# A change to a kernel

A Trainium2 kernel in raw Bass for eight cores. Each change is traced through the code before it is run; then its result is given, and at the end why.

## The inputs

From the reference program:

~~~python
kernel_name = 'mk_seq_postln_d1_jaxref_2048_2db7cd'
def setup_inputs(seed: int = 0):
    np.random.seed(seed)
    _w = jnp.asarray
    def _L0_attn_setup():
        import jax, jax.numpy as jnp
        import numpy as np
        EMBED_DIM = 2048
        NUM_HEADS = 32
        HEAD_DIM = EMBED_DIM // NUM_HEADS
        BATCH = 2
        SEQ_LEN = 2048
        key = jax.random.key(seed)
        ks = jax.random.split(key, 5)
        scale = 1.0 / np.sqrt(EMBED_DIM)
        x = jax.random.normal(ks[0], (BATCH, SEQ_LEN, EMBED_DIM), dtype=jnp.float32)
        Wq = jax.random.normal(ks[1], (EMBED_DIM, EMBED_DIM), dtype=jnp.float32) * scale
        Wk = jax.random.normal(ks[2], (EMBED_DIM, EMBED_DIM), dtype=jnp.float32) * scale
        Wv = jax.random.normal(ks[3], (EMBED_DIM, EMBED_DIM), dtype=jnp.float32) * scale
        Wo = jax.random.normal(ks[4], (EMBED_DIM, EMBED_DIM), dtype=jnp.float32) * scale
        return {'x': x, 'Wq': Wq, 'Wk': Wk, 'Wv': Wv, 'Wo': Wo}
    _L0_attn_in = _L0_attn_setup()
    def _L0_ffn_setup():
        import jax, jax.numpy as jnp
        import numpy as np
        D_MODEL = 2048
        D_FF = 8192
        def absmean_quant(w):
            scale = jnp.mean(jnp.abs(w))
            mask = (jnp.abs(w) >= scale * 0.7).astype(w.dtype)
            return jnp.sign(w) * mask
        key = jax.random.key(seed)
        k_x, k_w1, k_w2 = jax.random.split(key, 3)
        x = jax.random.normal(k_x, (4, 4096, D_MODEL), dtype=jnp.float32)
        w1 = jax.random.normal(k_w1, (D_FF, D_MODEL), dtype=jnp.float32)
        b1 = jnp.zeros((D_FF,), dtype=jnp.float32)
        w2 = jax.random.normal(k_w2, (D_MODEL, D_FF), dtype=jnp.float32)
        b2 = jnp.zeros((D_MODEL,), dtype=jnp.float32)
        return {'x': x, 'w1': w1, 'b1': b1, 'w2': w2, 'b2': b2}
    _L0_ffn_in = _L0_ffn_setup()
    _d = {
        "L0_attn_x": _L0_attn_in["x"],
        "L0_attn_Wq": _L0_attn_in["Wq"],
        "L0_attn_Wk": _L0_attn_in["Wk"],
        "L0_attn_Wv": _L0_attn_in["Wv"],
        "L0_attn_Wo": _L0_attn_in["Wo"],
        "L0_ffn_w1": _L0_ffn_in["w1"],
        "L0_ffn_b1": _L0_ffn_in["b1"],
        "L0_ffn_w2": _L0_ffn_in["w2"],
        "L0_ffn_b2": _L0_ffn_in["b2"],
    }
    _x0 = _d["L0_attn_x"]
    _d["L0_attn_x"] = jax.random.normal(jax.random.fold_in(jax.random.key(seed), 1), (8, 2048, 2048), dtype=_x0.dtype)
    del _x0
    return _d
~~~

## The kernel

This version passes the check below. Parts that the changes do not touch are left out, as marked.

~~~python
import contextlib
import numpy as np
import concourse.bass as bass
import concourse.mybir as mybir
from concourse.bass_utils import run_bass_kernel_spmd
F32 = mybir.dt.float32
BF16 = mybir.dt.bfloat16
FP8 = mybir.dt.float8e4
AF = mybir.ActivationFunctionType
ALU = mybir.AluOpType
AX = mybir.AxisListType.X
P = 128
S = 2048
E = 2048
FF = 8192
NB = 16
NF = 64
NG = 32
H = 1024
KB = 1024
INV_N = float(2.0 ** -24)
C07 = float(np.float32(0.7))
ONE_DOWN = float(np.float32(1.0 - 2.0 ** -24))
INV_E = 1.0 / 2048.0
EPS = 1e-5
BASE = 16512
A_OFF = BASE
B_OFF = BASE + 64 * KB
C_OFF = BASE + 128 * KB
def build_nc():
    nc = bass.Bass("TRN2", target_bir_lowering=False)
    x_tm = nc.dram_tensor("x_tm", [S, E], F32, kind="ExternalInput")
    x_ft = nc.dram_tensor("x_ft", [NB * P, E], F32, kind="ExternalInput")
    wk_t = nc.dram_tensor("wk_t", [NB * P, E], F32, kind="ExternalInput")
    wq_t = nc.dram_tensor("wq_t", [NB * P, E], F32, kind="ExternalInput")
    wo_t = nc.dram_tensor("wo_t", [NB * P, E], F32, kind="ExternalInput")
    wv_t = nc.dram_tensor("wv_t", [NB * P, E], F32, kind="ExternalInput")
    w1_t = nc.dram_tensor("w1_t", [FF, E], F32, kind="ExternalInput")
    w2_t = nc.dram_tensor("w2_t", [FF, E], F32, kind="ExternalInput")
    b1_t = nc.dram_tensor("b1_t", [P, NF], F32, kind="ExternalInput")
    b2_d = nc.dram_tensor("b2", [E], F32, kind="ExternalInput")
    id_d = nc.dram_tensor("ident_in", [P, P], F32, kind="ExternalInput")
    y = nc.dram_tensor("y", [S, E], F32, kind="ExternalOutput")
    x2_h = nc.dram_tensor("x2_h", [S, E], F32, kind="Internal")
    h_c = nc.dram_tensor("h_c", [7 * 2 * P, NG * 512], BF16, kind="Internal")
    w2_c = nc.dram_tensor("w2_c", [7 * P, NG * H], FP8, kind="Internal")
    thr_h = nc.dram_tensor("thr_h", [2, P], F32, kind="Internal")
    def rows(t, blk):
        return bass.AP(t, blk * P * E, [[E, P], [1, E]])
    with contextlib.ExitStack() as st:
        sem = lambda name: st.enter_context(nc.semaphore(name))
        sems = lambda name, n: [sem("%s%d" % (name, i)) for i in range(n)]
        d_x = sems("d_x", 16)
        d_w = sems("d_w", 8)
        d_xf = sems("d_xf", 3)
        d_st = sems("d_st", 2)
        d_xr = sems("d_xr", 3)
        d_x2 = sems("d_x2", 3)
        d_q = sems("d_q", 2)
        d_ws = sems("d_ws", 2)
        d_hs = sems("d_hs", 2)
        d_ss = sem("d_ss")
        d_ha = sems("d_ha", 5)
        d_wb = sems("d_wb", 5)
        d_r2 = sems("d_r2", 4)
        d_y = sems("d_y", 8)
        d_id = sem("d_id")
        d_b1 = sem("d_b1")
        d_b2 = sem("d_b2")
        d_th = sem("d_th")
        t_g = sem("t_g"); t_gt = sem("t_gt"); t_t = sem("t_t"); t_s = sem("t_s")
        t_b = sem("t_b"); t_m = sem("t_m"); t_y = sem("t_y")
        t_xt = sem("t_xt"); t_h = sem("t_h"); t_p = sem("t_p"); t_f = sem("t_f")
        v_g = sem("v_g"); v_gt = sem("v_gt"); v_t = sem("v_t")
        v_nm = sem("v_nm"); v_p = sem("v_p"); v_b = sem("v_b"); v_m = sem("v_m")
# ... lines 76 to 82 left out
        g_t = sem("g_t"); g_b2 = sem("g_b2"); g_lo = sem("g_lo"); g_r = sem("g_r")
        at = lambda name, cols, dt, off: nc.alloc_sbuf_tensor_at(name, [P, cols], dt, offset=off)
        xa = at("xa", 32768, BF16, A_OFF)
        tt = at("tt", 32768, BF16, A_OFF)
        bm = at("bm", 32768, BF16, A_OFF)
        x2 = at("x2", 32768, BF16, A_OFF)
        gg = at("gg", 32768, BF16, B_OFF)
        pp = at("pp", 32768, BF16, B_OFF)
# ... lines 91 to 96 left out
        sb = [at("sb%d" % i, 2048, F32, C_OFF + (40 + 8 * i) * KB) for i in range(2)]
        qs = [at("qs%d" % i, 2048, F32, C_OFF + (40 + 8 * i) * KB) for i in range(2)]
        qn = [at("qn%d" % i, 2048, BF16, C_OFF + (40 + 8 * i) * KB) for i in range(2)]
        p32 = at("p32", 2048, F32, C_OFF + 56 * KB)
        xz = [at("xz%d" % i, 2048, F32, C_OFF + 8 * i * KB) for i in range(3)]
        xb = [at("xb%d" % i, 2048, BF16, C_OFF + (24 + 4 * i) * KB) for i in range(2)]
        pq = [[at("pq%d_%d" % (i, b), 2048, BF16, C_OFF + (o + 4 * b) * KB) for b in range(2)]
              for i, o in enumerate((56, 8))]
        psum = [[at("pqs%d_%d" % (i, b), 1024, BF16, C_OFF + (o + 8 + 2 * b) * KB) for b in range(3)]
                for i, o in enumerate((56, 8))]
        stg = [at("stg0", 7168, FP8, C_OFF + 70 * KB), at("stg1", 7168, FP8, C_OFF + 63 * KB)]
        hst = [at("hst0", 4096, BF16, C_OFF + 22 * KB), at("hst1", 4096, BF16, A_OFF + 16 * KB)]
        hss = at("hss", 3072, BF16, C_OFF + 30 * KB)
        ua = at("ua", 1024, F32, C_OFF + 36 * KB)
        ub = at("ub", 1024, F32, C_OFF)
        uc = at("uc", 1024, F32, C_OFF + 4 * KB)
        ud = at("ud", 1024, F32, A_OFF + 24 * KB)
        ha = [at("ha%d" % i, 4096, BF16, o) for i, o in enumerate(
            (C_OFF + 40 * KB, C_OFF + 56 * KB, A_OFF, A_OFF + 32 * KB, A_OFF + 48 * KB))]
        wb = [at("wb%d" % i, 8192, FP8, o) for i, o in enumerate(
            (C_OFF + 48 * KB, C_OFF + 22 * KB, A_OFF + 8 * KB, A_OFF + 40 * KB, A_OFF + 56 * KB))]
        xr = [at("xr%d" % i, 2048, F32, C_OFF + o * KB) for i, o in enumerate((0, 8, 30, 64))]
# ... lines 119 to 129 left out
        mx4 = at("mx4", 4, F32, sm + 64)
        mx1 = at("mx1", 1, F32, sm + 96)
        nm = at("nm", 2, F32, sm + 128)
        rs = at("rs", 2, F32, sm + 160)
        rc = at("rc", 1, F32, sm + 192)
# ... lines 135 to 143 left out
        mr = at("mr", 1, F32, sm + 576)
        tsum = at("tsum", 1, F32, sm + 608)
        ps = st.enter_context(nc.psum_tensor("ps", [P, 4096], F32))
        bank = lambda b: ps[:, b * 512:b * 512 + 512]
        tbank = lambda b: ps[:, b * 512:b * 512 + 512].bitcast(BF16)
        g_items = [(r, c, max(r * P, c * 512)) for r in range(2, NB) for c in range(r // 4, 4)]
        g_upto = lambda r: 8 + sum(1 for q in g_items if q[0] <= r)
        gt = [(r, lo, min(lo + 8, NB)) for r in range(NB - 1) for lo in range(r + 1, NB, 8)]
        gt_of = lambda r: [i for i, q in enumerate(gt) if q[0] == r]
        NGT = len(gt)
        m_tiles = lambda i: range(2 * i - 8, 2 * i - 6) if i >= 4 else ()
        y_tile = lambda s: 24 + s - 2 if 2 <= s < 10 else None
        qseq = [(2, j) for j in range(32)] + [(1, 0), (1, 1)]
        for g in range(NG):
            qseq += [(1, 2 * g + 2), (1, 2 * g + 3)] if g + 1 < NG else [(2, 62), (2, 63)]
            if 1 <= g < NG - 1:
                qseq.append((2, 31 + g))
        NQ = len(qseq)
        q_of = {q: i for i, q in enumerate(qseq)}
        w_buf = lambda p: p % 2 if p < 12 else 0
        w_out = lambda b, p: sum(1 for q in range(p + 1) if w_buf(q) == b)
        def w1_op(g, name, k):
            a, b, s = pq[g % 2][0], pq[g % 2][1], psum[g % 2]
            t, o = {"P1": (a, 0), "P2": (a, H), "P4": (b, H), "P7": (b, 0),
                    "P5": (s[0], 0), "P6": (s[1], 0), "P3": (s[2], 0)}[name]
            return t[:, o + k * P:o + k * P + P]
        def x2_op(name, k, c):
            t, o = {"P1": (x2, 0), "P2": (x2, 16384), "P3": (x2, 24576),
                    "P5": (xt[0], 0), "P6": (xt[1], 0), "P7": (xt[2], 0), "P4": (xt[3], 0)}[name]
            return t[:, o + k * H + c * 512:o + k * H + c * 512 + 512]
# ... lines 174 to 184 left out
        def y_row(hf, w, i):
            return 2 * (4 * hf + i) + w
        with nc.Block("all", no_gpsimd_drain=True) as blk:
            @blk.gpsimd
            def _(g):
                for s in range(NB):
                    g.dma_start(out=xa[:, s * E:s * E + E], in_=rows(x_tm, s)).then_inc(d_x[s], 16)
                g.dma_start(out=ident[:], in_=bass.AP(id_d, 0, [[P, P], [1, P]])).then_inc(d_id, 16)
                def wload(n):
                    src = (wk_t, wq_t, wo_t, wv_t)[n // 16]
                    g.dma_start(out=wr[n % 8][:], in_=rows(src, n % 16)).then_inc(d_w[n % 8], 16)
                def tsums(p):
                    b = w_buf(p)
                    q = lambda i: stg[b][:, i * H:i * H + H]
                    g.wait_ge(v_q, q_of[(2, 2 * p + 1)] + 1)
                    g.tensor_tensor(q(4), q(1), q(0), op=ALU.subtract, saturate=False).then_inc(g_t, 1)
                    g.wait_ge(g_t, 4 * p + 1)
                    g.tensor_tensor(q(5), q(3), q(4), op=ALU.subtract, saturate=False).then_inc(g_t, 1)
                    g.wait_ge(g_t, 4 * p + 2)
                    g.tensor_tensor(q(6), q(2), q(5), op=ALU.subtract, saturate=False).then_inc(g_t, 1)
                    g.tensor_tensor(q(1), q(3), q(1), op=ALU.subtract, saturate=False).then_inc(g_t, 1)
                    g.wait_ge(g_t, 4 * p + 4)
                    g.dma_start(out=bass.AP(w2_c, p * H, [[NG * H, P], [P * NG * H, 7], [1, H]]),
                                in_=stg[b][:]).then_inc(d_ws[b], 16)
                def xfload(s):
                    g.dma_start(out=xf[s % 3][:], in_=rows(x_ft, s)).then_inc(d_xf[s % 3], 16)
                for n in range(8):
                    wload(n)
                for n in range(8, 64):
                    o = n - 8
                    if o < 16:
                        g.wait_ge(t_t, 16 * (o // 4 + 1))
                    elif o < 32:
                        g.wait_ge(t_s, 4 * (o - 15))
                    elif o < 48:
                        g.wait_ge(t_b, 16 * ((o - 32) // 4 + 1))
                    else:
                        g.wait_ge(t_m, 4 * (o - 47))
                    if n == 56:
                        xfload(0)
                        xfload(1)
                    wload(n)
                    if n >= 56:
                        for j in m_tiles(n - 56):
                            if j % 2:
                                tsums(j // 2)
                for i in range(8, 16):
                    for j in m_tiles(i):
                        if j % 2:
                            tsums(j // 2)
                g.wait_ge(d_ws[1], 16 * w_out(1, 11))
                xfload(2)
                for s in range(NB):
                    if s + 3 < NB:
                        g.wait_ge(t_y, 4 * (s + 1))
                        xfload(s + 3)
                    g.wait_ge(v_z, s + 1)
                    g.dma_start(out=rows(x2_h, s), in_=xz[s % 3][:]).then_inc(d_x2[s % 3], 16)
                    j = y_tile(s)
                    if j is not None and j % 2:
                        tsums(j // 2)
                for p in range(16, NG):
                    tsums(p)
                g.wait_ge(d_b2, 16)
                for hf in range(2):
# ... lines 250 to 265 left out
            @blk.sync
            def _(sy):
                sy.dma_start(out=b1s[:], in_=bass.AP(b1_t, 0, [[NF, P], [1, NF]])).then_inc(d_b1, 16)
                def spread(k):
                    sy.wait_ge(v_acc, k + 1)
                    sy.dma_start(out=bass.AP(thr_h, k * P, [[1, P], [1, 1]]), in_=wacc[:, k:k + 1]
                                 ).then_inc(d_th, 16)
                    sy.wait_ge(d_th, 32 * k + 16)
                    sy.dma_start(out=tb[:], in_=bass.AP(thr_h, k * P, [[0, P], [1, P]])).then_inc(d_th, 16)
                sy.wait_ge(d_x[14], 16)
                for i in range(128):
                    if i >= 2:
                        sy.wait_ge(a_st, i - 1)
                    src = w2_t if i < 64 else w1_t
                    sy.dma_start(out=sb[i % 2][:], in_=rows(src, i % 64)).then_inc(d_st[i % 2], 16)
                    if i == 104:
                        spread(0)
                def xres(s):
                    sy.dma_start(out=xz[s % 3][:], in_=rows(x_tm, s)).then_inc(d_xr[s % 3], 16)
                def qload(q):
                    if q < NQ:
                        which, j = qseq[q]
                        if q >= 2:
                            sy.wait_ge(v_q, q - 1)
                        sy.dma_start(out=qs[q % 2][:], in_=rows(w1_t if which == 1 else w2_t, j)
                                     ).then_inc(d_q[q % 2], 16)
                sy.wait_ge(a_st, 128)
                qload(0)
                qload(1)
                for i in range(NB):
                    if i == 9:
                        spread(1)
                    for j in m_tiles(i):
                        qload(j + 2)
                    if i >= 10 and i % 2 == 0:
                        sy.wait_ge(t_m, 4 * i)
                        xres((i - 10) // 2)
                for s in range(NB):
                    if y_tile(s) is not None:
                        qload(y_tile(s) + 2)
                    if 13 <= s < 15:
                        qload(s + 21)
                    if s + 3 < NB:
                        sy.wait_ge(d_x2[s % 3], 16 * (s // 3 + 1))
                        xres(s + 3)
                for q in range(36, NQ):
                    qload(q)
                def pieces(m):
                    n, kg = m // 4, m % 4
                    hf, name = n // 7, f_order[n % 7]
                    if m == 0:
                        sy.wait_ge(v_q, NQ)
                    elif m == 1:
                        sy.wait_ge(t_h, 7 * (NG - 1))
                    elif m < 5:
                        sy.wait_ge(t_h, 7 * NG)
                    elif (m - 5) % 4 == 3:
                        sy.wait_ge(t_f, m - 4)
                    else:
                        sy.wait_ge(t_p, (m - 5) // 4 * 3 + (m - 5) % 4 + 1)
                    if n == 0:
                        for b in range(2):
                            sy.wait_ge(d_ws[b], 16 * w_out(b, 8 * kg + 7))
                        if m == 1:
                            sy.wait_ge(d_hs[0], 16 * 16)
                        for b in range(2):
                            sy.wait_ge(d_hs[b], 16 * (4 * kg + 4))
                        sy.wait_ge(d_ss, 16 * (8 * kg + 8))
                    sy.dma_start(out=wb[m % 5][:],
                                 in_=bass.AP(w2_c, wb_slot[name] * P * NG * H + kg * 8 * H,
                                             [[NG * H, P], [1, 8 * H]])).then_inc(d_wb[m % 5], 16)
                    sy.dma_start(out=ha[m % 5][:],
                                 in_=bass.AP(h_c, (ha_slot[name] * 2 + hf) * P * NG * 512 + kg * 8 * 512,
                                             [[NG * 512, P], [1, 8 * 512]])).then_inc(d_ha[m % 5], 16)
                def resid(r):
                    hf, w, i = r // 8, r // 4 % 2, r % 4
                    if r >= 4:
                        sy.wait_ge(g_r, r - 3)
                    sy.dma_start(out=xr[i][:], in_=rows(x2_h, y_row(hf, w, i))).then_inc(d_r2[i], 16)
                for m in range(56):
                    pieces(m)
                    if m == 4:
                        sy.wait_ge(d_hs[1], 16 * 16)
                        sy.wait_ge(a_h, 4 * NG)
                        for i in range(3):
                            sy.wait_ge(d_x2[i], 16 * (6 if i == 0 else 5))
                        sy.dma_start(out=b2b[:], in_=bass.AP(b2_d, 0, [[0, P], [1, E]])).then_inc(d_b2, 16)
                    for hf in range(2):
                        if 5 <= m - 28 * hf < 9:
# ... lines 355 to 361 left out
            def _(t):
# ... lines 363 to 440 left out
                def b_mms(n, k0, k1):
                    jc, f = n // 16, n % 16
                    for k in range(k0, k1):
                        w = 32 + 4 * jc + k // 4
                        if f == 0 and k % 4 == 0:
                            t.wait_ge(d_w[w % 8], 16 * (w // 8 + 1))
                        m = t.matmul(bank(n % 8), pp[:, k * E + f * P:k * E + f * P + P],
                                     wr[w % 8][:, (k % 4) * 512:(k % 4) * 512 + 512],
                                     start=(k == 0), stop=(k == NB - 1))
                    return m
# ... lines 451 to 455 left out
                for n in range(4):
                    b_mms(n, 15, 16).then_inc(t_b, 1)
                for n in range(4, 64):
                    if n < 8:
                        t.wait_ge(a_exp, 16)
                    else:
                        t.wait_ge(v_b, n - 7)
                    b_mms(n, 0, 16).then_inc(t_b, 1)
                for n in range(64):
                    i, jc = n // 4, n % 4
                    w = 48 + i
                    if n < 8:
                        t.wait_ge(v_b, max(57 + n, 16 * (jc + 1) if n < 4 else 0))
                    else:
                        t.wait_ge(v_m, n - 7)
# ... lines 471 to 477 left out
                def x2_transposes(s):
                    t.wait_ge(v_xb, s + 1)
                    if s >= 1:
                        t.wait_ge(a_xc, s)
                    for d in range(NB):
                        m = t.transpose(tbank(6 + d // 8)[:, (d % 8) * P:(d % 8) * P + P],
                                        xb[s % 2][:, d * P:d * P + P], ident[:])
                    m.then_inc(t_xt, 1)
# ... lines 486 to 504 left out
                def product(g, name, c):
                    for k in range(8):
                        m = t.matmul(bank(h_bank[name] + c), w1_op(g, name, k), x2_op(name, k, c),
                                     start=(k == 0), stop=(k == 7))
                    if c == 1:
                        m.then_inc(t_h, 1)
# ... lines 511 to 547 left out
                def f_mms(m, i, k0, k1, cs):
                    for k in range(k0, k1):
                        for c in cs:
                            mmi = t.matmul(bank(2 * i + c), ha[m % 5][:, k * 512 + i * P:k * 512 + i * P + P],
                                           wb[m % 5][:, k * H + c * 512:k * H + c * 512 + 512],
                                           start=(m % 4 == 0 and k == 0), stop=(m % 4 == 3 and k == 7))
                    return mmi
                def f_ready(m):
                    t.wait_ge(d_wb[m % 5], 16 * (m // 5 + 1))
                    t.wait_ge(d_ha[m % 5], 16 * (m // 5 + 1))
                for n in range(13):
                    for kg in range(4):
                        m = 4 * n + kg
                        f_ready(m)
                        for i in range(4):
                            if kg == 0:
                                if n > 0:
                                    t.wait_ge(v_f, 4 * (n - 1) + i + 1)
                                else:
                                    t.wait_ge(v_u, u_cnt(NG - 1, ("11", "U2", "21", "12")[i]))
                            last = f_mms(m, i, 0, 8, (0, 1))
                            if kg == 3 and i < 3:
                                last.then_inc(t_f, 1)
                        last.then_inc(t_f if kg == 3 else t_p, 1)
                for i in range(4):
                    t.wait_ge(v_f, 4 * 12 + i + 1)
# ... lines 574 to 585 left out
            def _(v):
                for i in range(8):
# ... lines 588 to 590 left out
                    v.tensor_copy(gg[:, r * E + lo:r * E + c * 512 + 512],
                                  bank(i)[:, lo - c * 512:512]).then_inc(v_g, 1)
                def g_back(r):
                    for i in gt_of(r):
                        _, lo, hi = gt[i]
                        v.wait_ge(t_gt, i + 1)
                        v.tensor_copy(bass.AP(gg, lo * E + r * P, [[32768, P], [E, hi - lo], [1, P]]),
                                      tbank(6 + i % 2)[:, 0:(hi - lo) * P]).then_inc(v_gt, 1)
                for i, (r, c, lo) in enumerate(g_items):
                    v.wait_ge(t_g, 9 + i)
                    v.tensor_copy(gg[:, r * E + lo:r * E + c * 512 + 512],
                                  bank(i % 6)[:, lo - c * 512:512]).then_inc(v_g, 1)
                    if c == 3:
                        g_back(r - 2)
                for n in range(64):
                    fc, i = n // 16, n % 16
                    v.wait_ge(t_t, n + 1)
                    v.tensor_copy(tt[:, i * E + fc * 512:i * E + fc * 512 + 512],
                                  bank(n % 6 if n < 16 else (n - 16) % 8)).then_inc(v_t, 1)
                    if n == 0:
                        g_back(NB - 2)
                for e in range(NB):
                    for c in range(4):
                        v.wait_ge(t_s, 4 * e + c + 1)
                        v.reduce_max(mx4[:, c:c + 1], bank(4 * (e % 2) + c), axis=AX)
                    v.drain()
                    v.reduce_max(mx1[:], mx4[:], axis=AX)
                    v.drain()
                    v.tensor_scalar(nm[:, e % 2:e % 2 + 1], mx1[:], -0.125, None, op0=ALU.mult
                                    ).then_inc(v_nm, 1)
                    v.wait_ge(a_exp, e + 1)
                    v.reciprocal(rc[:], rs[:, e % 2:e % 2 + 1])
                    v.drain()
                    v.tensor_scalar(pp[:, e * E:e * E + E], p32[:], rc[:], None, op0=ALU.mult
                                    ).then_inc(v_p, 1)
                def weight_sum(k):
                    v.wait_ge(a_st, 64 * k + 64)
                    v.reduce_sum(wacc[:, k:k + 1], sacc[:, 64 * k:64 * k + 64], axis=AX).then_inc(v_acc, 1)
                def threshold(k):
                    v.wait_ge(d_th, 32 * k + 32)
                    v.reduce_sum(tsum[:], tb[:], axis=AX)
                    v.drain()
                    v.tensor_scalar(thr[:, k:k + 1], tsum[:], INV_N, C07, op0=ALU.mult, op1=ALU.mult)
                    v.drain()
                    v.tensor_scalar(thr[:, 2 + k:3 + k], thr[:, k:k + 1], -1.0, None, op0=ALU.mult)
                    v.drain()
                weight_sum(0)
                for n in range(64):
                    jc, f = n // 16, n % 16
                    v.wait_ge(t_b, n + 1)
                    v.tensor_copy(bm[:, f * E + jc * 512:f * E + jc * 512 + 512], bank(n % 8)
                                  ).then_inc(v_b, 1)
                def quant(j):
                    q = q_of[(2, j)]
                    g, b = j // 2, j % 2
                    w = w_buf(g)
                    if b == 0 and w_out(w, g) > 1:
                        v.wait_ge(d_ws[w], 16 * (w_out(w, g) - 1))
                    dst = stg[w][:, b * 2 * H:b * 2 * H + 2 * H]
                    v.wait_ge(d_q[q % 2], 16 * (q // 2 + 1))
                    v.tensor_scalar(dst, qs[q % 2][:], thr[:, 2:3], None, op0=ALU.is_le, saturate=False)
                    v.drain()
                    v.scalar_tensor_tensor(dst, qs[q % 2][:], thr[:, 0:1], dst,
                                           op0=ALU.is_ge, op1=ALU.subtract, saturate=False).then_inc(v_q, 1)
                def w1_add(j):
                    q = q_of[(1, j)]
                    dst = pq[j // 2 % 2][j % 2][:]
                    v.wait_ge(a_sg, sg_cnt(q))
                    v.tensor_tensor(dst, dst, qn[q % 2][:], op=ALU.add).then_inc(v_q, 1)
                def w1_sums(g):
                    a, b, s = pq[g % 2][0], pq[g % 2][1], psum[g % 2]
                    v.wait_ge(v_q, q_of[(1, 2 * g + 1)] + 1)
                    if g == 0:
                        v.wait_ge(t_y, 60)
                    v.tensor_tensor(s[0][:], b[:, 0:H], b[:, H:2 * H], op=ALU.add)
                    v.drain()
                    v.tensor_tensor(s[1][:], s[0][:], a[:, 0:H], op=ALU.subtract)
                    v.drain()
                    v.tensor_tensor(s[2][:], a[:, H:2 * H], s[1][:], op=ALU.subtract)
                    v.drain()
                    v.tensor_tensor(b[:, 0:H], a[:, 0:H], b[:, 0:H], op=ALU.subtract).then_inc(v_s, 1)
                threshold(0)
                for i in range(NB):
                    for jc in range(4):
                        n = 4 * i + jc
                        v.wait_ge(t_m, n + 1)
                        v.tensor_copy(mm[:, i * E + jc * 512:i * E + jc * 512 + 512], bank(n % 8)
                                      ).then_inc(v_m, 1)
                    if i == 8:
                        weight_sum(1)
                    for j in m_tiles(i):
                        quant(j)
                threshold(1)
                v.tensor_scalar(edge[:, 0:1], thr[:, 1:2], ONE_DOWN, None, op0=ALU.mult)
                v.drain()
                v.tensor_scalar(edge[:, 1:2], edge[:, 0:1], -1.0, None, op0=ALU.mult).then_inc(v_th, 1)
                def moments():
                    v.tensor_tensor(s2t[:], ns1[:], ns1[:], op=ALU.mult)
                    v.drain()
                    v.scalar_tensor_tensor(vt[:], sq1[:], 2048.0, s2t[:],
                                           op0=ALU.mult, op1=ALU.subtract)
                    v.drain()
                    v.tensor_scalar(ve[:], vt[:], INV_E * INV_E, EPS, op0=ALU.mult, op1=ALU.add)
                    v.drain()
# ... lines 695 to 751 left out
                def hsums(i):
                    h = lambda k: hst[i % 2][:, k * H:k * H + H]
                    s = lambda k: hss[:, k * H:k * H + H]
                    v.wait_ge(a_h, 4 * i + 4)
                    if i >= 1:
                        v.wait_ge(d_ss, 16 * i)
                    v.tensor_tensor(s(0), h(1), h(3), op=ALU.add)
                    v.drain()
                    v.tensor_tensor(s(1), s(0), h(0), op=ALU.subtract)
                    v.tensor_tensor(h(1), h(0), h(1), op=ALU.subtract)
                    v.drain()
                    v.tensor_tensor(s(2), h(2), s(1), op=ALU.subtract).then_inc(v_hs, 1)
                for g in range(NG):
# ... lines 765 to 772 left out
                    v.tensor_tensor(ub[:], two(h_bank["P6"]), ua[:], op=ALU.add).then_inc(v_u, 1)
                    if g + 1 < NG:
                        w1_add(2 * g + 2)
                    else:
                        quant(62)
                    v.wait_ge(t_h, h_cnt(g, "P7"))
                    v.wait_ge(v_u, u_cnt(g, "U2"))
                    v.tensor_tensor(uc[:], two(h_bank["P7"]), ub[:], op=ALU.add).then_inc(v_u, 1)
                    if g + 1 < NG:
                        w1_add(2 * g + 3)
                    v.wait_ge(t_h, h_cnt(g, "P5"))
# ... lines 784 to 788 left out
                    v.tensor_tensor(ua[:], two(h_bank["P2"]), ua[:], op=ALU.add).then_inc(v_u, 1)
                    if g + 1 < NG:
                        w1_sums(g + 1)
                    if 1 <= g < NG - 1:
                        quant(31 + g)
                    elif g == NG - 1:
                        quant(63)
                    v.wait_ge(t_h, h_cnt(g, "P4"))
                    v.wait_ge(v_u, u_cnt(g, "22"))
                    v.tensor_tensor(uc[:], two(h_bank["P4"]), uc[:], op=ALU.add).then_inc(v_u, 1)
                    v.wait_ge(t_h, h_cnt(g, "P3"))
                    v.wait_ge(v_u, u_cnt(g, "U4"))
                    v.tensor_tensor(ub[:], two(h_bank["P3"]), ub[:], op=ALU.add).then_inc(v_u, 1)
                hsums(NG - 1)
                def add_to(dst, src, acc, i, cols=(0, H)):
                    lo, hi = cols
                    return v.scalar_tensor_tensor(dst[:, lo:hi], ps[:, 2 * i * 512 + lo % H:2 * i * 512 + lo % H + hi - lo],
                                                  0.0, src[:, lo:hi], op0=ALU.add, op1=ALU.add, accum_out=acc)
# ... lines 807 to 878 left out
            def _(a):
                def stat(i):
                    a.wait_ge(d_st[i % 2], 16 * (i // 2 + 1))
                    a.activation(sb[i % 2][:], sb[i % 2][:], AF.Abs, accum_out=sacc[:, i:i + 1]
                                 ).then_inc(a_st, 1)
                for i in range(44):
                    stat(i)
                for e in range(NB):
                    stat(44 + 2 * e)
                    a.wait_ge(v_nm, e + 1)
                    if e >= 1:
                        a.wait_ge(v_p, e)
                    a.activation(p32[:], ps[:, 2048 * (e % 2):2048 * (e % 2) + 2048], AF.Exp,
                                 bias=nm[:, e % 2:e % 2 + 1], scale=0.125,
                                 accum_out=rs[:, e % 2:e % 2 + 1]).then_inc(a_exp, 1)
                    stat(45 + 2 * e)
                for i in range(76, 128):
                    stat(i)
                def x2_copy(s):
                    a.wait_ge(t_xt, s + 1)
                    a.copy(bass.AP(x2, s % 2 * 8192 + s // 2 * P, [[32768, P], [16384, 2], [H, 8], [1, P]]),
                           ps[:, 3072:4096].bitcast(BF16).rearrange("p (a b c) -> p a b c", a=2, b=8)
                           ).then_inc(a_xc, 1)
                def w1_signs(j):
                    q = q_of[(1, j)]
                    g, b = j // 2, j % 2
                    if b == 0:
                        if g == 0:
                            a.wait_ge(v_th, 1)
                            a.wait_ge(d_ws[1], 16 * w_out(1, 11))
                        elif g == 1:
                            a.wait_ge(d_x2[1], 16 * 5)
                            a.wait_ge(d_x2[2], 16 * 5)
                        else:
                            a.wait_ge(t_h, 7 * (g - 1))
                    a.wait_ge(d_q[q % 2], 16 * (q // 2 + 1))
                    a.activation(pq[g % 2][b][:], qs[q % 2][:], AF.Sign, bias=edge[:, 1:2], scale=ONE_DOWN)
                    a.activation(qn[q % 2][:], qs[q % 2][:], AF.Sign, bias=edge[:, 0:1], scale=ONE_DOWN
                                 ).then_inc(a_sg, 1)
                for s in range(NB):
# ... lines 919 to 928 left out
                    a.activation(rstd[:], rec[:], AF.Sqrt).then_inc(a_rs, 1)
                    if s >= 1:
                        x2_copy(s - 1)
                    if s in (12, 13):
                        w1_signs(s - 12)
                def hstore(g):
                    a.wait_ge(v_hs, g + 1)
                    a.dma_start(out=bass.AP(h_c, g * 512, [[NG * 512, P], [P * NG * 512, 8], [1, 512]]),
                                in_=hst[g % 2][:]).then_inc(d_hs[g % 2], 16)
                    a.dma_start(out=bass.AP(h_c, 8 * P * NG * 512 + g * 512,
                                            [[NG * 512, P], [P * NG * 512, 6], [1, 512]]),
                                in_=hss[:]).then_inc(d_ss, 16)
                a.wait_ge(d_b1, 16)
                def gelu(g, name):
                    h = hst[g % 2]
                    b1c = b1s[:, 2 * g + int(name[0]) - 1:2 * g + int(name[0])]
                    slot = {"11": 0, "12": 1, "21": 2, "22": 3}[name]
                    a.wait_ge(v_u, u_cnt(g, name))
                    src = {"11": ua, "22": ud, "21": uc, "12": ub}[name][:]
                    a.activation(h[:, slot * H:slot * H + H], src, AF.Gelu, bias=b1c, scale=0.5).then_inc(a_h, 1)
                for g in range(NG):
# ... lines 950 to 954 left out
                        x2_copy(NB - 1)
                    if g + 1 < NG:
                        w1_signs(2 * g + 2)
                        w1_signs(2 * g + 3)
                    if g == 0:
                        a.wait_ge(d_x2[2], 16 * 5)
                    elif g == 1:
                        a.wait_ge(v_xt, 8)
                    else:
                        a.wait_ge(d_hs[g % 2], 16 * (g // 2))
                    for name in ("22", "11", "21", "12"):
                        gelu(g, name)
                        if name == "22" and g >= 1:
                            hstore(g - 1)
                hstore(NG - 1)
                for o in range(NB):
                    hf, w, i = o // 8, 1 - o // 4 % 2, o % 4
# ... lines 972 to 1005 left out
_NC_CACHE = {}
def _get_nc():
    if "nc" not in _NC_CACHE:
        _NC_CACHE["nc"] = build_nc()
    return _NC_CACHE["nc"]
# ... lines 1011 to 1016 left out
    def col_blocks(w):
        return f32(w.reshape(16, P, -1, P).transpose(2, 1, 0, 3)).reshape(-1, E)
    def col_chunks(w):
        return f32(w.reshape(4, 4, P, 4, 512).transpose(3, 0, 2, 1, 4)).reshape(-1, E)
# ... lines 1021 to 1031 left out
~~~

## The check

Each version is built for the chip and then run in the instruction-level simulator with its race detector on. The run must end, and the outputs must be finite and agree with the reference within bounds. A version can fail by a data race, a semaphore race, a deadlock, NaN or inf, wrong values, a read of memory that it has not written, or a refusal by the build. The simulator fills memory that was never written with NaN and refuses most reads of bytes that still belong to an earlier tile.

## Change 1, to the kernel above

~~~diff
--- before.py
+++ after.py
@@ -57,7 +57,7 @@
         d_xr = sems("d_xr", 3)
         d_x2 = sems("d_x2", 3)
         d_q = sems("d_q", 2)
-        d_ws = sems("d_ws", 2)
+        d_ws = sems("d_ws", 3)
         d_hs = sems("d_hs", 2)
         d_ss = sem("d_ss")
         d_ha = sems("d_ha", 5)
@@ -104,7 +104,7 @@
               for i, o in enumerate((56, 8))]
         psum = [[at("pqs%d_%d" % (i, b), 1024, BF16, C_OFF + (o + 8 + 2 * b) * KB) for b in range(3)]
                 for i, o in enumerate((56, 8))]
-        stg = [at("stg0", 7168, FP8, C_OFF + 70 * KB), at("stg1", 7168, FP8, C_OFF + 63 * KB)]
+        stg = [at("stg%d" % i, 7168, FP8, C_OFF + o * KB) for i, o in enumerate((70, 63, 56))]
         hst = [at("hst0", 4096, BF16, C_OFF + 22 * KB), at("hst1", 4096, BF16, A_OFF + 16 * KB)]
         hss = at("hss", 3072, BF16, C_OFF + 30 * KB)
         ua = at("ua", 1024, F32, C_OFF + 36 * KB)
@@ -151,16 +151,20 @@
         gt = [(r, lo, min(lo + 8, NB)) for r in range(NB - 1) for lo in range(r + 1, NB, 8)]
         gt_of = lambda r: [i for i, q in enumerate(gt) if q[0] == r]
         NGT = len(gt)
-        m_tiles = lambda i: range(2 * i - 8, 2 * i - 6) if i >= 4 else ()
-        y_tile = lambda s: 24 + s - 2 if 2 <= s < 10 else None
-        qseq = [(2, j) for j in range(32)] + [(1, 0), (1, 1)]
+        EARLY = 62
+        b_at = (56, 60)
+        m_tile = lambda i, half: 2 + 2 * i + half
+        y_tile = lambda s: 34 + s - 2 if 2 <= s < 10 else None
+        h_tile = lambda g: 41 + g if 1 <= g < 23 else None
+        qseq = [(2, j) for j in range(42)] + [(1, 0), (1, 1)]
         for g in range(NG):
-            qseq += [(1, 2 * g + 2), (1, 2 * g + 3)] if g + 1 < NG else [(2, 62), (2, 63)]
-            if 1 <= g < NG - 1:
-                qseq.append((2, 31 + g))
+            if g + 1 < NG:
+                qseq += [(1, 2 * g + 2), (1, 2 * g + 3)]
+            if h_tile(g) is not None:
+                qseq.append((2, h_tile(g)))
         NQ = len(qseq)
         q_of = {q: i for i, q in enumerate(qseq)}
-        w_buf = lambda p: p % 2 if p < 12 else 0
+        w_buf = lambda p: (0, 2, 1)[(16 - p) % 3] if p <= 16 else 2 * (p % 2) if p <= 20 else 0
         w_out = lambda b, p: sum(1 for q in range(p + 1) if w_buf(q) == b)
         def w1_op(g, name, k):
             a, b, s = pq[g % 2][0], pq[g % 2][1], psum[g % 2]
@@ -203,9 +207,10 @@
                     g.wait_ge(g_t, 4 * p + 2)
                     g.tensor_tensor(q(6), q(2), q(5), op=ALU.subtract, saturate=False).then_inc(g_t, 1)
                     g.tensor_tensor(q(1), q(3), q(1), op=ALU.subtract, saturate=False).then_inc(g_t, 1)
-                    g.wait_ge(g_t, 4 * p + 4)
-                    g.dma_start(out=bass.AP(w2_c, p * H, [[NG * H, P], [P * NG * H, 7], [1, H]]),
-                                in_=stg[b][:]).then_inc(d_ws[b], 16)
+                    if p >= 21:
+                        g.wait_ge(g_t, 4 * p + 4)
+                        g.dma_start(out=bass.AP(w2_c, p * H, [[NG * H, P], [P * NG * H, 7], [1, H]]),
+                                    in_=stg[b][:]).then_inc(d_ws[b], 16)
                 def xfload(s):
                     g.dma_start(out=xf[s % 3][:], in_=rows(x_ft, s)).then_inc(d_xf[s % 3], 16)
                 for n in range(8):
@@ -224,16 +229,15 @@
                         xfload(0)
                         xfload(1)
                     wload(n)
+                    if n == 55:
+                        tsums(0)
                     if n >= 56:
-                        for j in m_tiles(n - 56):
-                            if j % 2:
-                                tsums(j // 2)
-                for i in range(8, 16):
-                    for j in m_tiles(i):
-                        if j % 2:
-                            tsums(j // 2)
-                g.wait_ge(d_ws[1], 16 * w_out(1, 11))
+                        tsums(1 + n - 56)
+                for i in range(8, 15):
+                    tsums(1 + i)
+                g.wait_ge(d_ws[1], 16 * w_out(1, 16))
                 xfload(2)
+                tsums(16)
                 for s in range(NB):
                     if s + 3 < NB:
                         g.wait_ge(t_y, 4 * (s + 1))
@@ -243,7 +247,7 @@
                     j = y_tile(s)
                     if j is not None and j % 2:
                         tsums(j // 2)
-                for p in range(16, NG):
+                for p in range(21, NG):
                     tsums(p)
                 g.wait_ge(d_b2, 16)
                 for hf in range(2):
@@ -266,10 +270,11 @@
             @blk.sync
             def _(sy):
                 sy.dma_start(out=b1s[:], in_=bass.AP(b1_t, 0, [[NF, P], [1, NF]])).then_inc(d_b1, 16)
-                def spread(k):
+                def spread_out(k):
                     sy.wait_ge(v_acc, k + 1)
                     sy.dma_start(out=bass.AP(thr_h, k * P, [[1, P], [1, 1]]), in_=wacc[:, k:k + 1]
                                  ).then_inc(d_th, 16)
+                def spread_in(k):
                     sy.wait_ge(d_th, 32 * k + 16)
                     sy.dma_start(out=tb[:], in_=bass.AP(thr_h, k * P, [[0, P], [1, P]])).then_inc(d_th, 16)
                 sy.wait_ge(d_x[14], 16)
@@ -278,8 +283,10 @@
                         sy.wait_ge(a_st, i - 1)
                     src = w2_t if i < 64 else w1_t
                     sy.dma_start(out=sb[i % 2][:], in_=rows(src, i % 64)).then_inc(d_st[i % 2], 16)
-                    if i == 104:
-                        spread(0)
+                    if i == 96:
+                        spread_out(0)
+                    if i == 100:
+                        spread_in(0)
                 def xres(s):
                     sy.dma_start(out=xz[s % 3][:], in_=rows(x_tm, s)).then_inc(d_xr[s % 3], 16)
                 def qload(q):
@@ -290,13 +297,15 @@
                         sy.dma_start(out=qs[q % 2][:], in_=rows(w1_t if which == 1 else w2_t, j)
                                      ).then_inc(d_q[q % 2], 16)
                 sy.wait_ge(a_st, 128)
-                qload(0)
-                qload(1)
+                for q in range(4):
+                    qload(q)
                 for i in range(NB):
-                    if i == 9:
-                        spread(1)
-                    for j in m_tiles(i):
-                        qload(j + 2)
+                    if i == 1:
+                        spread_out(1)
+                    if i == 4:
+                        spread_in(1)
+                    for half in range(2):
+                        qload(m_tile(i, half) + 2)
                     if i >= 10 and i % 2 == 0:
                         sy.wait_ge(t_m, 4 * i)
                         xres((i - 10) // 2)
@@ -304,11 +313,11 @@
                     if y_tile(s) is not None:
                         qload(y_tile(s) + 2)
                     if 13 <= s < 15:
-                        qload(s + 21)
+                        qload(s + 31)
                     if s + 3 < NB:
                         sy.wait_ge(d_x2[s % 3], 16 * (s // 3 + 1))
                         xres(s + 3)
-                for q in range(36, NQ):
+                for q in range(46, NQ):
                     qload(q)
                 def pieces(m):
                     n, kg = m // 4, m % 4
@@ -324,7 +333,7 @@
                     else:
                         sy.wait_ge(t_p, (m - 5) // 4 * 3 + (m - 5) % 4 + 1)
                     if n == 0:
-                        for b in range(2):
+                        for b in range(3):
                             sy.wait_ge(d_ws[b], 16 * w_out(b, 8 * kg + 7))
                         if m == 1:
                             sy.wait_ge(d_hs[0], 16 * 16)
@@ -609,20 +618,6 @@
                                   bank(n % 6 if n < 16 else (n - 16) % 8)).then_inc(v_t, 1)
                     if n == 0:
                         g_back(NB - 2)
-                for e in range(NB):
-                    for c in range(4):
-                        v.wait_ge(t_s, 4 * e + c + 1)
-                        v.reduce_max(mx4[:, c:c + 1], bank(4 * (e % 2) + c), axis=AX)
-                    v.drain()
-                    v.reduce_max(mx1[:], mx4[:], axis=AX)
-                    v.drain()
-                    v.tensor_scalar(nm[:, e % 2:e % 2 + 1], mx1[:], -0.125, None, op0=ALU.mult
-                                    ).then_inc(v_nm, 1)
-                    v.wait_ge(a_exp, e + 1)
-                    v.reciprocal(rc[:], rs[:, e % 2:e % 2 + 1])
-                    v.drain()
-                    v.tensor_scalar(pp[:, e * E:e * E + E], p32[:], rc[:], None, op0=ALU.mult
-                                    ).then_inc(v_p, 1)
                 def weight_sum(k):
                     v.wait_ge(a_st, 64 * k + 64)
                     v.reduce_sum(wacc[:, k:k + 1], sacc[:, 64 * k:64 * k + 64], axis=AX).then_inc(v_acc, 1)
@@ -635,11 +630,20 @@
                     v.tensor_scalar(thr[:, 2 + k:3 + k], thr[:, k:k + 1], -1.0, None, op0=ALU.mult)
                     v.drain()
                 weight_sum(0)
-                for n in range(64):
-                    jc, f = n // 16, n % 16
-                    v.wait_ge(t_b, n + 1)
-                    v.tensor_copy(bm[:, f * E + jc * 512:f * E + jc * 512 + 512], bank(n % 8)
-                                  ).then_inc(v_b, 1)
+                for e in range(NB):
+                    for c in range(4):
+                        v.wait_ge(t_s, 4 * e + c + 1)
+                        v.reduce_max(mx4[:, c:c + 1], bank(4 * (e % 2) + c), axis=AX)
+                    v.drain()
+                    v.reduce_max(mx1[:], mx4[:], axis=AX)
+                    v.drain()
+                    v.tensor_scalar(nm[:, e % 2:e % 2 + 1], mx1[:], -0.125, None, op0=ALU.mult
+                                    ).then_inc(v_nm, 1)
+                    v.wait_ge(a_exp, e + 1)
+                    v.reciprocal(rc[:], rs[:, e % 2:e % 2 + 1])
+                    v.drain()
+                    v.tensor_scalar(pp[:, e * E:e * E + E], p32[:], rc[:], None, op0=ALU.mult
+                                    ).then_inc(v_p, 1)
                 def quant(j):
                     q = q_of[(2, j)]
                     g, b = j // 2, j % 2
@@ -670,16 +674,22 @@
                     v.drain()
                     v.tensor_tensor(b[:, 0:H], a[:, 0:H], b[:, 0:H], op=ALU.subtract).then_inc(v_s, 1)
                 threshold(0)
+                for n in range(64):
+                    jc, f = n // 16, n % 16
+                    v.wait_ge(t_b, n + 1)
+                    v.tensor_copy(bm[:, f * E + jc * 512:f * E + jc * 512 + 512], bank(n % 8)
+                                  ).then_inc(v_b, 1)
+                    if n in b_at:
+                        quant(b_at.index(n))
+                weight_sum(1)
                 for i in range(NB):
                     for jc in range(4):
                         n = 4 * i + jc
                         v.wait_ge(t_m, n + 1)
                         v.tensor_copy(mm[:, i * E + jc * 512:i * E + jc * 512 + 512], bank(n % 8)
                                       ).then_inc(v_m, 1)
-                    if i == 8:
-                        weight_sum(1)
-                    for j in m_tiles(i):
-                        quant(j)
+                        if jc % 2:
+                            quant(m_tile(i, jc // 2))
                 threshold(1)
                 v.tensor_scalar(edge[:, 0:1], thr[:, 1:2], ONE_DOWN, None, op0=ALU.mult)
                 v.drain()
@@ -773,8 +783,6 @@
                     v.tensor_tensor(ub[:], two(h_bank["P6"]), ua[:], op=ALU.add).then_inc(v_u, 1)
                     if g + 1 < NG:
                         w1_add(2 * g + 2)
-                    else:
-                        quant(62)
                     v.wait_ge(t_h, h_cnt(g, "P7"))
                     v.wait_ge(v_u, u_cnt(g, "U2"))
                     v.tensor_tensor(uc[:], two(h_bank["P7"]), ub[:], op=ALU.add).then_inc(v_u, 1)
@@ -789,10 +797,8 @@
                     v.tensor_tensor(ua[:], two(h_bank["P2"]), ua[:], op=ALU.add).then_inc(v_u, 1)
                     if g + 1 < NG:
                         w1_sums(g + 1)
-                    if 1 <= g < NG - 1:
-                        quant(31 + g)
-                    elif g == NG - 1:
-                        quant(63)
+                    if h_tile(g) is not None:
+                        quant(h_tile(g))
                     v.wait_ge(t_h, h_cnt(g, "P4"))
                     v.wait_ge(v_u, u_cnt(g, "22"))
                     v.tensor_tensor(uc[:], two(h_bank["P4"]), uc[:], op=ALU.add).then_inc(v_u, 1)
@@ -881,19 +887,25 @@
                     a.wait_ge(d_st[i % 2], 16 * (i // 2 + 1))
                     a.activation(sb[i % 2][:], sb[i % 2][:], AF.Abs, accum_out=sacc[:, i:i + 1]
                                  ).then_inc(a_st, 1)
-                for i in range(44):
+                for i in range(EARLY):
                     stat(i)
                 for e in range(NB):
-                    stat(44 + 2 * e)
+                    stat(EARLY + 2 * e)
                     a.wait_ge(v_nm, e + 1)
                     if e >= 1:
                         a.wait_ge(v_p, e)
                     a.activation(p32[:], ps[:, 2048 * (e % 2):2048 * (e % 2) + 2048], AF.Exp,
                                  bias=nm[:, e % 2:e % 2 + 1], scale=0.125,
                                  accum_out=rs[:, e % 2:e % 2 + 1]).then_inc(a_exp, 1)
-                    stat(45 + 2 * e)
-                for i in range(76, 128):
+                    stat(EARLY + 1 + 2 * e)
+                for i in range(EARLY + 32, 128):
                     stat(i)
+                def wstore(p):
+                    a.wait_ge(g_t, 4 * p + 4)
+                    a.dma_start(out=bass.AP(w2_c, p * H, [[NG * H, P], [P * NG * H, 7], [1, H]]),
+                                in_=stg[w_buf(p)][:]).then_inc(d_ws[w_buf(p)], 16)
+                for p in range(17):
+                    wstore(p)
                 def x2_copy(s):
                     a.wait_ge(t_xt, s + 1)
                     a.copy(bass.AP(x2, s % 2 * 8192 + s // 2 * P, [[32768, P], [16384, 2], [H, 8], [1, P]]),
@@ -905,7 +917,8 @@
                     if b == 0:
                         if g == 0:
                             a.wait_ge(v_th, 1)
-                            a.wait_ge(d_ws[1], 16 * w_out(1, 11))
+                            for w in (1, 2):
+                                a.wait_ge(d_ws[w], 16 * w_out(w, 20))
                         elif g == 1:
                             a.wait_ge(d_x2[1], 16 * 5)
                             a.wait_ge(d_x2[2], 16 * 5)
@@ -929,6 +942,8 @@
                     a.activation(rstd[:], rec[:], AF.Sqrt).then_inc(a_rs, 1)
                     if s >= 1:
                         x2_copy(s - 1)
+                    if s in (4, 6, 8, 10):
+                        wstore(15 + s // 2)
                     if s in (12, 13):
                         w1_signs(s - 12)
                 def hstore(g):
@@ -955,6 +970,9 @@
                         x2_copy(NB - 1)
                     if g + 1 < NG:
                         w1_signs(2 * g + 2)
+                    if g >= 1:
+                        hstore(g - 1)
+                    if g + 1 < NG:
                         w1_signs(2 * g + 3)
                     if g == 0:
                         a.wait_ge(d_x2[2], 16 * 5)
@@ -964,8 +982,6 @@
                         a.wait_ge(d_hs[g % 2], 16 * (g // 2))
                     for name in ("22", "11", "21", "12"):
                         gelu(g, name)
-                        if name == "22" and g >= 1:
-                            hstore(g - 1)
                 hstore(NG - 1)
                 for o in range(NB):
                     hf, w, i = o // 8, 1 - o // 4 % 2, o % 4
~~~

### Trace

1. The diff, hunk by hunk.
   - `d_ws` grows from 2 to 3 semaphores.
   - `stg` gets a third buffer at C_OFF+56 KB. The three are 70–77, 63–70 and 56–63 KB.
   - `EARLY = 62`, `b_at` and `h_tile` are new, `m_tile` replaces `m_tiles`, and `y_tile`, `qseq` and `w_buf` are redefined.
   - In gpsimd, `tsums` stores only for p >= 21, and its calls move to n == 55 and later.
   - In sync, `spread` splits into `spread_out` (i == 96) and `spread_in` (i == 100). Four `qload`s come first, and `pieces` waits on three `d_ws`.
   - In vector, the softmax loop moves below `weight_sum(0)`. The bm copy loop moves below `threshold(0)`. `quant` runs in the bm and mm loops, and `weight_sum(1)` runs between them.
   - In scalar, 62 early stats replace 44. `wstore` is new, `w1_signs` waits change and `hstore` moves.

2. Tile numbering. `qseq` has W2 tiles 0..41 first. `b_at` gives tiles 0 and 1. `m_tile(i, half)` gives 2 at i = 0 and 33 at i = 15, half = 1. `y_tile` gives 34 at s = 2 and 41 at s = 9. `h_tile` gives 42 at g = 1 and 63 at g = 22. Each of the 64 tiles appears once, so `q_of` has an entry for every quant call.

3. Buffer choice. For p <= 16 the index is `(16 - p) % 3` into (0, 2, 1). p = 0 gives 16 % 3 = 1, buffer 2; p = 1 gives buffer 0; p = 2 gives buffer 1; p = 16 gives buffer 0. Then 17 and 19 use buffer 2, 18 and 20 use buffer 0, and the rest use buffer 0. Buffer 1 is used for p = 2, 5, 8, 11, 14, so `w_out(1, 16)` and `w_out(1, 20)` are both 5. The changed waits on `d_ws[1]` ask for 80, which five stores of 16 supply.

4. Does `stg2` collide with `p32` (56–64 KB)? The first writer is `quant(0)` at n == 56 of the bm loop. The last reader of `p32` is the vector's `v.tensor_scalar(pp[...], p32[:], ...)` at e = 15, earlier on the same queue. Between them stands `v.wait_ge(t_b, n + 1)`, and the B matmuls that raise `t_b` read the `pp` that this instruction wrote. The printed `b_mms` shows that read; its wait on `v_p` is in left-out lines. No conflict is established here.

5. The stat schedule in scalar. Each `stat(i)` adds 1 to `a_st`. `for i in range(EARLY)` runs 0..61 and leaves `a_st` = 62. At e = 0 `stat(EARLY + 2 * e)` is stat 62, giving 63. Next comes `a.wait_ge(v_nm, e + 1)`, that is v_nm >= 1. Only after the Exp does `stat(EARLY + 1 + 2 * e)` run stat 63 and bring `a_st` to 64. The scalar queue is strict FIFO on the PSUM page of the Trainium skill, and the wait stands in its instruction stream, so stat 63 cannot be issued ahead of it.

6. Who raises `v_nm`? The printed increment is the softmax loop's `v.tensor_scalar(nm[:, e % 2:e % 2 + 1], mx1[:], -0.125, ...).then_inc(v_nm, 1)`. In the new order the vector reaches that loop after `weight_sum(0)`. With k = 0, `weight_sum` begins with `v.wait_ge(a_st, 64 * k + 64)`, that is a_st >= 64.

7. Can both waits be met? The vector at `weight_sum(0)` needs a_st = 64 before it computes the first row maximum. Scalar stops at a_st = 63 until the first row's `nm` is posted. The increment that the vector lacks is stat 63, which lies behind scalar's wait. The increment that scalar lacks lies behind the vector's wait.

8. Is another source of either count possible? `a_st` rises in `stat`, and all printed stat calls are on scalar; the remaining ones, `range(EARLY + 32, 128)`, come after the softmax loop. The left-out vector lines before this point (588–590) belong to the first `for i in range(8)` evacuation loop, whose visible increment is `v_g`. The later left-out vector and scalar ranges stand after the blocked waits, so they cannot run first. The two queues therefore close a cycle.

9. Did the former order avoid this? Before the change the vector ran the whole softmax loop and then `weight_sum(0)`. Scalar had then done 44 + 32 = 76 stats by itself, so the wait for 64 was met with no further help from the vector. The move put the wait ahead of the work it depends on. With 62 early stats plus stat 62, the count falls short by exactly one.

10. Could data loading alter it? Sync at i = 64 waits for a_st >= 63, which is reached, so the loads for stats up to 64 are issued. At i = 65 it waits for a_st >= 64 and stops as well. The first 63 stats have their data, and lateness only delays the same end state. TensorE can fill the score banks for the first rows, but it never touches `v_nm` or `a_st` in printed lines. Gpsimd reaches `g.wait_ge(t_s, ...)` for its weight loads and then starves.

11. Remaining places, briefly. `spread_out(0)` at i = 96 needs a_st >= 95, which is stat 94, after the softmax loop; `threshold(0)` follows that loop in vector, so this chain would order correctly by itself. The four leading `qload`s need v_q >= 2 from `quant(0)` and `quant(1)`, which precede `weight_sum(1)`; `spread_out(1)` then follows. That chain also runs forward.

12. `wstore` in scalar waits g_t >= 4p + 4, and `tsums(p)` gives four increments each, in p order. The stores for p = 17..20 come at s = 4, 6, 8, 10 as 15 + s // 2, after y tiles 35, 37, 39 and 41 at s = 3, 5, 7 and 9. Operands are the same DRAM pattern and FP8 source as before, moved to a queue that already issues `hstore`. Nothing here is reached before step 7's stop.

13. Weighing. The new storage and tile numbers check out where printed, and no earlier refusal or race shows. The cycle between `v.wait_ge(a_st, 64)` and `a.wait_ge(v_nm, 1)` holds on every schedule and comes before any new quant, store or buffer is used. The forecast is a run that stops with scalar at a_st = 63 and the vector waiting for 64.

Verdict before the run: it deadlocks (chance of passing: 2 in 100).

### Result

The version deadlocked.

~~~text
DeadlockException: Deadlock detected!
simulate(): machine quiescent with 5 timeline(s) still parked — deadlock:
  Core 0: ACT waits for DVE, DVE waits for ACT.
  Core 0: ACT is stuck at I-19065 (EventSemaphore, just before kernel.py:897): v_nm (Sem183) is 0 and must be >= 1. DVE I-15986 (TensorScalarPtr, kernel.py:640) would add 1, but comes 13 instructions after I-15973, where DVE is stuck; 15 more instructions would add to it.
  Core 0: DVE is stuck at I-15973 (EventSemaphore, just before kernel.py:623): a_st (Sem202) is 63 and must be >= 64. ACT I-19068 (Activation, kernel.py:888) would add 1, but comes 3 instructions after I-19065, where ACT is stuck; 64 more instructions would add to it.
  Core 0: PL is stuck at I-207 (EventSemaphore, just before kernel.py:199): t_s (Sem172) is 8 and must be >= 12. PE I-3607 (Matmult, kernel.py:446) would add 1, but comes 16 instructions after I-3591, where PE is stuck; 55 more instructions would add to it.
  Core 0: PE is stuck at I-3591 (EventSemaphore, just before kernel.py:446): a_exp (Sem203) is 0 and must be >= 1. ACT I-19066 (Activation, kernel.py:897) would add 1, but comes 1 instruction after I-19065, where ACT is stuck; 15 more instructions would add to it.
  Core 0: SP is stuck at I-812 (EventSemaphore, just before kernel.py:285): a_st (Sem202) is 63 and must be >= 64. ACT I-19068 (Activation, kernel.py:888) would add 1, but comes 3 instructions after I-19065, where ACT is stuck; 64 more instructions would add to it.
~~~

## Trying a fix

Steps 5 to 7 found this fault: ACT holds at `v_nm` 0 of 1 while DVE holds at `a_st` 63 of 64, line 623. `EARLY = 62` leaves the sum's last statistic behind ACT's wait. All 64 W2 statistics must precede the softmax; `EARLY = 64` does that and keeps the hoisted `weight_sum(0)`.

~~~diff
--- before.py
+++ after.py
@@ -152,5 +152,5 @@
         gt_of = lambda r: [i for i, q in enumerate(gt) if q[0] == r]
         NGT = len(gt)
-        EARLY = 62
+        EARLY = 64
         b_at = (56, 60)
         m_tile = lambda i, half: 2 + 2 * i + half
~~~

Statistics 0 to 63 depend only on loads, so `a_st` reaches 64 before scalar first waits for `v_nm`. The softmax then takes 64 to 95 and the tail 96 to 127, so each column is still written once. Sync reaches `spread_out(0)` with `v_acc` already raised. The remaining risk is what the deadlock hid: the third staging buffer beside tiles placed in left-out lines, and the earlier `hstore`, whose `v_hs` producer has an unseen call. Both look consistent with the printed waits. Chance of passing: 85 in 100.

The patched version stopped with an error in the simulator.

~~~text
RuntimeError: Attempt to update semaphore #137 d_ws0 in software dma but it must start at 0 and instead its value is 128
~~~

### A second try, on top of the first

The first fault is gone: no deadlock over `a_st` and `v_nm` is reported, and another fault that it hid now shows. A software DMA, one that Pool issues, may update only a semaphore that starts at 0, but `d_ws0` holds 128. `w_buf` gives buffer 0 to p = 1, 4, 7, 10, 13, 16, 18 and 20, and ACT's `wstore` adds 16 for each: 8 * 16 = 128. The change moved those stores to ACT but left p >= 21 in `tsums`, which adds to the same `d_ws[0]`. A repair must give Pool's eleven stores a semaphore of their own, and carry it into `w_out`, into the reuse wait of `quant` and into `pieces`. Moving these stores to ACT would instead add waits among its GELUs. `d_ws[1]` and `d_ws[2]` have ACT stores only.

~~~diff
--- before.py
+++ after.py
@@ -58,5 +58,5 @@
         d_x2 = sems("d_x2", 3)
         d_q = sems("d_q", 2)
-        d_ws = sems("d_ws", 3)
+        d_ws = sems("d_ws", 4)
         d_hs = sems("d_hs", 2)
         d_ss = sem("d_ss")
@@ -166,5 +166,6 @@
         q_of = {q: i for i, q in enumerate(qseq)}
         w_buf = lambda p: (0, 2, 1)[(16 - p) % 3] if p <= 16 else 2 * (p % 2) if p <= 20 else 0
-        w_out = lambda b, p: sum(1 for q in range(p + 1) if w_buf(q) == b)
+        w_sem = lambda p: w_buf(p) if p < 21 else 3
+        w_out = lambda b, p: sum(1 for q in range(p + 1) if w_sem(q) == b)
         def w1_op(g, name, k):
             a, b, s = pq[g % 2][0], pq[g % 2][1], psum[g % 2]
@@ -211,5 +212,5 @@
                         g.wait_ge(g_t, 4 * p + 4)
                         g.dma_start(out=bass.AP(w2_c, p * H, [[NG * H, P], [P * NG * H, 7], [1, H]]),
-                                    in_=stg[b][:]).then_inc(d_ws[b], 16)
+                                    in_=stg[b][:]).then_inc(d_ws[w_sem(p)], 16)
                 def xfload(s):
                     g.dma_start(out=xf[s % 3][:], in_=rows(x_ft, s)).then_inc(d_xf[s % 3], 16)
@@ -334,6 +335,7 @@
                         sy.wait_ge(t_p, (m - 5) // 4 * 3 + (m - 5) % 4 + 1)
                     if n == 0:
-                        for b in range(3):
-                            sy.wait_ge(d_ws[b], 16 * w_out(b, 8 * kg + 7))
+                        for b in range(4):
+                            if w_out(b, 8 * kg + 7) > 0:
+                                sy.wait_ge(d_ws[b], 16 * w_out(b, 8 * kg + 7))
                         if m == 1:
                             sy.wait_ge(d_hs[0], 16 * 16)
@@ -649,6 +651,7 @@
                     g, b = j // 2, j % 2
                     w = w_buf(g)
-                    if b == 0 and w_out(w, g) > 1:
-                        v.wait_ge(d_ws[w], 16 * (w_out(w, g) - 1))
+                    ws = w if g < 22 else 3
+                    if b == 0 and w_out(ws, g - 1) > 0:
+                        v.wait_ge(d_ws[ws], 16 * w_out(ws, g - 1))
                     dst = stg[w][:, b * 2 * H:b * 2 * H + 2 * H]
                     v.wait_ge(d_q[q % 2], 16 * (q // 2 + 1))
~~~

Pool's first store finds `d_ws[3]` at 0. `quant` for pair 21 waits for 128 on `d_ws[0]`, the store of pair 20; pair 22 waits for 16 on `d_ws[3]`, and each later pair for 16 more. `pieces` asks for 48 there at kg = 2 and 176 at kg = 3. The waits on buffers 1 and 2 keep their counts. The remaining risk is a left-out wait that uses `d_ws[0]`, or a race in the later phases that have not been shown to run. Chance of passing: 85 in 100.

The patched version passed the check.

The run confirms both repairs together and, on eight cores in the simulator, the new buffers and moved stores; the patched version was not run on a chip. Both faults are cured and no printed part is given up. "All 64 W2 statistics must precede the softmax" is too strong: with `EARLY = 63`, stat 63 would run before ACT's first `v_nm` wait. "A repair must give" is too: moving Pool's stores to ACT would also leave no Pool DMA on `d_ws[0]`.

## Why change 1 failed

A wait cannot be met by an increment queued behind a wait that depends on it. That follows from the code and from in-order queues (the PSUM page of the Trainium skill calls the ScalarE and VectorE queues strict FIFO). Before the change the whole softmax loop stood ahead of `weight_sum(0)`, so its wait held back no row maximum.

The second fault has its own rule: a semaphore that a software DMA updates has to start at 0. The simulator enforces it, and the DMA page of the Trainium skill asks for a dedicated DMA semaphore that is 0 at its first DMA use. Before the change Pool issued every store counted on `d_ws`, so each semaphore was 0 at Pool's first store on it.

A chip would hang on the first fault too: both waits are program instructions, and the debugging page of the skill lists unsatisfiable semaphore waits as a cause of hangs.

The trace in hindsight. The forecast of a deadlock was right, and steps 5 to 7 decided it.

Step 9 is false in one count: "Scalar had then done 44 + 32 = 76 stats". When DVE leaves the old loop, only 75 are certain, since the last Exp follows stat 74 and stat 75 comes after it. In the old order stat 63 came after row 9's Exp, so the 64 was met either way.

Step 10's predicted stops for sync and Pool match the message. Step 4 partly rested on left-out lines for the `v_p` wait. The chains of steps 11 and 12 lay beyond the stop, and they ran to the end in the patched version. Step 12 checked the moved stores' counts and operands but missed that ACT and Pool stores share `d_ws[0]`. That was a second fault, hidden by the deadlock.

To carry over. When a wait moves ahead of a loop that exchanges semaphores with another engine, count how far that engine gets before its first wait on the loop. Here the count was 62 + 1 = 63 against a wait for 64. When some DMAs of a stream move to another engine, check also which engines then update each semaphore: one that a Pool DMA updates has to be 0 at that first use.
